# A change to a kernel

A Trainium2 kernel in raw Bass. Each change is traced through the code before it is run; then its result is given, and at the end why.

## The inputs

The reference program's inputs, by name, type and shape:

~~~text
x: float32 [3125, 128]
src: int32 [50000]
dst: int32 [50000]
edge_type_200: int32 [50000]
edge_type_8: int32 [50000]
edge_weight: float32 [50000]
node_type_8: int32 [3125]
L0_gnn_z: float32 [200, 128]
L0_gnn_Wc_w: float32 [256, 128]
L0_gnn_P_w: float32 [384, 128]
L0_gnn_y_w: float32 [128, 8]
L0_gnn_residual_weight: float32 [1]
L1_gnn_W: float32 [128, 128]
L1_gnn_att_src: float32 [4, 32]
L1_gnn_att_dst: float32 [4, 32]
L1_gnn_bias: float32 [128]
L1_gnn_gamma: float32 [128]
L1_gnn_beta: float32 [128]
L2_gnn_W: float32 [128, 128]
L2_gnn_a_src: float32 [1, 4, 32]
L2_gnn_a_dst: float32 [1, 4, 32]
L3_gnn_w_comp_k: float32 [8, 4]
L3_gnn_w_basis_k: float32 [4, 16384]
L3_gnn_w_comp_q: float32 [8, 4]
L3_gnn_w_basis_q: float32 [4, 16384]
L3_gnn_w_comp_v: float32 [8, 4]
L3_gnn_w_basis_v: float32 [4, 16384]
L3_gnn_w_comp_a: float32 [8, 4]
L3_gnn_w_basis_a: float32 [4, 16384]
L3_gnn_relation_pri: float32 [8, 8]
L3_gnn_relation_att: float32 [8, 8, 16, 16]
L3_gnn_relation_msg: float32 [8, 8, 16, 16]
L3_gnn_loop_weight: float32 [128, 128]
L3_gnn_bias: float32 [128]
~~~

## The kernel

This version passes the check below. Parts that the changes do not touch are left out, as marked.

~~~python
import numpy as np
import concourse.bass as bass
import concourse.mybir as mybir
from contextlib import ExitStack, contextmanager
F32 = mybir.dt.float32
BF16 = mybir.dt.bfloat16
I32 = mybir.dt.int32
ALU = mybir.AluOpType
ACT = mybir.ActivationFunctionType
AX = mybir.AxisListType
P = 128
N_NODES = 3125
N_EDGES = 50000
D = 128
WINDOWS = -(-N_NODES // P)
LAST_NODES = N_NODES - (WINDOWS - 1) * P
N_PAD = WINDOWS * P
EDGE_TILES = -(-N_EDGES // P)
GROUP = 4
RING = 4
USED_STEPS = EDGE_TILES + WINDOWS - 1
TRIPS = -(-USED_STEPS // (GROUP * RING))
# ... lines 23 to 28 stand in the diff
FULL_TILES = N_EDGES // P
TAIL = N_EDGES - FULL_TILES * P
LAST_ROWS = FULL_TILES - (IC - 1) * IP
# ... lines 32 to 34 left out
HALF_RELS = RELS // 2
TYPES = 8
BASES = 4
SLOPE = 0.2
GAT_ROW = D + 4
H8, H4 = 8, 4
# ... lines 41 to 45 left out
def unique(c, name):
    c.serial += 1
    return f"{name}_{c.serial}"
@contextmanager
def semaphore(nc, c, name):
    handle = nc.alloc_semaphore(unique(c, name))
    c.semaphores.append(handle)
    yield handle
# ... lines 54 to 58 left out
class Chain:
    def __init__(self, engine, sem):
        self.engine, self.sem, self.n = engine, sem, 0
    def __call__(self, instruction):
        self.n += 1
        instruction.then_inc(self.sem, 1)
        self.engine.wait_ge(self.sem, self.n)
def done(q):
    return q + 1 + RING
def before(q, ring=RING):
# ... lines 69 to 71 left out
def load_constants(nc, c, a):
    with semaphore(nc, c, "const_done") as const_done, semaphore(nc, c, "x_loaded") as x_loaded, \
            semaphore(nc, c, "vec_done") as vec_done, nc.sbuf_tensor(unique(c, "iota_i"), [P, 512], I32) as iota_i, \
            nc.sbuf_tensor(unique(c, "down_i"), [P, 2], I32) as down_i, nc.Block() as block:
        @block.gpsimd
        def _(pool):
            nc.gpsimd.memset(c.ident[:], 0.0).then_inc(const_done, 1)
            pool.wait_ge(const_done, 1)
            nc.gpsimd.affine_select(out=c.ident[:], in_=c.ident[:], compare_op=ALU.not_equal, fill=1.0, base=0,
                                    pattern=[[-1, P]], channel_multiplier=1).then_inc(const_done, 1)
            nc.gpsimd.iota(iota_i[:], pattern=[[1, 512]], base=0, channel_multiplier=0).then_inc(const_done, 1)
            nc.gpsimd.iota(down_i[:], pattern=[[HALF_RELS, 2]], base=0, channel_multiplier=1).then_inc(const_done, 1)
        @block.vector
        def _(dve):
            chain = Chain(dve, vec_done)
            chain(nc.vector.memset(c.x[:], 0.0))
            chain(nc.vector.memset(c.ones[:], 1.0))
            dve.wait_ge(const_done, 4)
            chain(nc.vector.tensor_copy(c.down[:], down_i[:]))
            chain(nc.vector.tensor_copy(c.ident_b[:], c.ident[:]))
            chain(nc.vector.tensor_copy(c.iota[:], iota_i[:]))
        @block.sync
        def _(sp):
            sp.wait_ge(vec_done, 1)
            whole = (WINDOWS - 1) * P
            sp.dma_start(c.x[:, 0:WINDOWS - 1, :], a["x"][0:whole, :].rearrange("(w n) d -> n w d", n=P)).then_inc(x_loaded, 16)
            sp.dma_start(c.x[0:LAST_NODES, WINDOWS - 1, :], a["x"][whole:N_NODES, :]).then_inc(x_loaded, 16)
            sp.wait_ge(x_loaded, 32)
def build_steps(nc, c, a):
    with ExitStack() as st:
        def sb(name, shape, dt=F32):
            return st.enter_context(nc.sbuf_tensor(unique(c, name), shape, dt))
# ... lines 104 to 110 left out
        after = sb("after", [IP, STEPS])
# ... lines 112 to 121 left out
        vec_done = st.enter_context(semaphore(nc, c, "vec_done"))
# ... lines 123 to 126 left out
        block = st.enter_context(nc.Block())
        sources = [(a["dst"], 0), (a["dst"], 1), (a["src"], 0), (a["edge_type_200"], 0), (a["edge_type_8"], 0)]
        @block.sync
        def _(sp):
            sp.wait_ge(cleared, 6)
            n = 0
            for k in range(6):
                source, off = (a["edge_weight"], 0) if k == 5 else sources[k]
                to = nat[:, 5] if k == 5 else nat_i[:, k]
                rows = (IC - 1) * IP
                sp.dma_start(to[:, 0:IC - 1, :],
                             source[off:off + rows * P].rearrange("(c p e) -> p c e", p=IP, e=P)).then_inc(loaded, 16)
                sp.dma_start(to[0:LAST_ROWS, IC - 1, :],
                             source[off + rows * P:off + FULL_TILES * P].rearrange("(p e) -> p e", e=P)).then_inc(loaded, 16)
# ... lines 141 to 145 left out
        def _(pool):
            nc.gpsimd.iota(tile_i[:], pattern=[[IP, IC]], base=0, channel_multiplier=1).then_inc(tiles_numbered, 1)
        @block.vector
        def _(dve):
# ... lines 150 to 191 left out
            dve.sem_inc(taken, 1)
# ... lines 193 to 212 left out
        def _(pe):
# ... lines 214 to 220 left out
            for k in range(NCH):
                for i in range(IC):
                    last = nc.tensor.matmul(c.banks[k // 4][0:CH, (k % 4) * P:(k % 4 + 1) * P],
                                            pick[:, i, k * CH:(k + 1) * CH], nat[:, 0, i, :],
                                            start=i == 0, stop=i == IC - 1)
            last.then_inc(by_chunk, 1)
            for k in range(2):
                for i in range(IC):
                    last = nc.tensor.matmul(c.banks[2 + k][0:H8, 0:STEPS], ends[:, k, i, :], pick[:, i, :],
# ... lines 230 to 239 stand in the diff
                for k in range(NCH):
                    last = nc.tensor.transpose(c.banks[b][0:CH, k * P:(k + 1) * P], source[:, k * CH:(k + 1) * CH], c.ident[:])
                last.then_inc(turned, 1)
        @block.vector
        def _(dve):
            nc.vector.memset(row_pad[:], -1.0).then_inc(copied, 1)
            for b in range(2):
                dve.wait_ge(turned, b + 1)
                nc.vector.tensor_copy(row_parts[:, b].rearrange("s k e -> s (k e)"), c.banks[b][0:CH, :]).then_inc(copied, 1)
        @block.sync
        def _(sp):
            sp.wait_ge(copied, 3)
# ... lines 252 to 258 stand in the diff
    chain(nc.vector.tensor_single_scalar(c.mean[:], c.mean[:], 1.0 / D, ALU.mult))
    chain(nc.vector.tensor_tensor(c.h[:], c.x[:], c.mean[:].unsqueeze(2).to_broadcast(wide), ALU.subtract))
    chain(nc.vector.tensor_tensor(c.wide_a[:], c.h[:], c.h[:], ALU.mult))
    chain(nc.vector.tensor_reduce(c.rstd[:], c.wide_a[:], AX.X, ALU.add))
# ... lines 263 to 265 left out
    chain(nc.vector.tensor_tensor(c.h[:], c.h[:], c.rstd[:].unsqueeze(2).to_broadcast(wide), ALU.mult))
    chain(nc.vector.tensor_single_scalar(c.h[:], c.h[:], 0.0, ALU.max))
def normalise(nc, c):
    with semaphore(nc, c, "stats_ready") as c.stats_ready, semaphore(nc, c, "root_ready") as c.root_ready, \
            semaphore(nc, c, "vec_done") as vec_done, nc.Block() as block:
        @block.vector
        def _(dve):
            layernorm(nc, c, Chain(dve, vec_done))
        @block.scalar
        def _(act):
            act.wait_ge(c.stats_ready, 1)
            nc.scalar.activation(c.rstd[:], c.rstd[:], ACT.Sqrt).then_inc(c.root_ready, 1)
def transpose_windows(nc, c, source, to):
    groups = -(-WINDOWS // 4)
    with semaphore(nc, c, "group_ready") as group_ready, semaphore(nc, c, "group_taken") as group_taken, nc.Block() as block:
        @block.tensor
        def _(pe):
            for g in range(groups):
                if g >= 4:
                    pe.wait_ge(group_taken, g - 3)
                for w in range(4 * g, min(4 * g + 4, WINDOWS)):
                    last = nc.tensor.transpose(c.banks[g % 4][:, (w % 4) * P:(w % 4 + 1) * P], source[:, w, :], c.ident[:])
                last.then_inc(group_ready, 1)
        @block.scalar
        def _(act):
            for g in range(groups):
                n = (min(4 * g + 4, WINDOWS) - 4 * g) * P
                act.wait_ge(group_ready, g + 1)
                nc.scalar.copy(to[:, 4 * g * P:4 * g * P + n], c.banks[g % 4][:, 0:n]).then_inc(group_taken, 1)
def project(nc, c, weights, width, to):
    with semaphore(nc, c, "window_ready") as window_ready, semaphore(nc, c, "window_taken") as window_taken, nc.Block() as block:
        @block.tensor
        def _(pe):
            for w in range(WINDOWS):
                if w >= 4:
                    pe.wait_ge(window_taken, w - 3)
                nc.tensor.matmul(c.banks[w % 4][:, 0:width], c.h_t[:, w * P:(w + 1) * P], weights,
                                 start=True, stop=True).then_inc(window_ready, 1)
        @block.scalar
        def _(act):
            for w in range(WINDOWS):
                act.wait_ge(window_ready, w + 1)
                nc.scalar.copy(to[:, w, 0:width], c.banks[w % 4][:, 0:width]).then_inc(window_taken, 1)
def split_three(nc, chain, value, parts, rest):
    chain(nc.vector.tensor_copy(parts[0], value))
    chain(nc.vector.tensor_tensor(rest, value, parts[0], ALU.subtract))
    chain(nc.vector.tensor_copy(parts[1], rest))
    chain(nc.vector.tensor_tensor(rest, rest, parts[1], ALU.subtract))
    chain(nc.vector.tensor_copy(parts[2], rest))
def edge_softmax(nc, c, heads):
    hd = heads
    with ExitStack() as st:
# ... lines 318 to 324 left out
        vec_done = st.enter_context(semaphore(nc, c, "vec_done"))
        turned = st.enter_context(semaphore(nc, c, "logits_turned"))
# ... lines 327 to 334 left out
        block = st.enter_context(nc.Block())
# ... lines 336 to 339 left out
        def _(pe):
            pe.wait_ge(masked, 1)
            for k in range(NCH):
# ... lines 343 to 346 left out
                last.then_inc(turned, 1)
# ... lines 348 to 367 left out
        def _(dve):
            chain = Chain(dve, vec_done)
            nc.vector.tensor_tensor(c.logits[:, 0:hd, :], c.logits[:, 0:hd, :],
                                    c.outside[:].unsqueeze(1).to_broadcast([P, hd, STEPS]), ALU.add).then_inc(masked, 1)
            for k in range(NCH):
                dve.wait_ge(turned, k + 1)
# ... lines 374 to 403 left out
            dve.sem_inc(maxima, 1)
# ... lines 405 to 410 left out
        def _(act):
            for h in range(hd):
                act.wait_ge(args, h + 1)
                nc.scalar.activation(c.shares[:, :, h], c.logits[:, h, :], ACT.Exp)
# ... lines 415 to 419 left out
    _, windows = nc.values_load_multi_w_load_instructions(
        c.window_i[0:1, bass.ds(q * GROUP, GROUP)], engines=[engine.engine], min_val=0, max_val=WINDOWS - 1,
        skip_runtime_bounds_check_because="build_steps clamps every window to 0..WINDOWS - 1")
    return windows
def pass_b(nc, c, heads):
    width = D + 2 * heads
    with ExitStack() as st:
        def sb(name, shape, dt=F32):
            return st.enter_context(nc.sbuf_tensor(unique(c, name), shape, dt))
# ... lines 429 to 432 left out
        parts = [sb(f"part{k}", [P, RING, GROUP, width], BF16) for k in range(3)]
# ... lines 434 to 447 left out
        block = st.enter_context(nc.Block())
# ... lines 449 to 451 left out
        def _(sp):
            with sp.Fori(0, TRIPS) as t:
                for g in range(RING):
                    q = t * RING + g
                    sp.wait_ge(weighted_ready, q + 1)
                    sp.dma_start(values[:, g].rearrange("p u d -> p (u d)"),
                                 c.stash[:, bass.ds(q * (GROUP * D), GROUP * D)]).then_inc(values_in[g], 16)
        @block.gpsimd
        def _(pool):
            pool.sem_inc(part2_ready, RING)
            with pool.Fori(0, TRIPS) as t:
                for g in range(RING):
                    q = t * RING + g
                    pool.wait_ge(part1_ready, done(q))
                    pool.sem_inc(issue, 1)
                    nc.gpsimd.tensor_tensor(parts[2][:, g], rest[:, g], parts[1][:, g], ALU.subtract).then_inc(part2_ready, 1)
# ... lines 468 to 543 left out
def attention(nc, c, heads, pass_a):
    with nc.sbuf_tensor(unique(c, c.layer + "_logits"), [P, heads, STEPS], F32) as c.logits:
        pass_a()
        with nc.sbuf_tensor(unique(c, c.layer + "_shares"), [P, STEPS, 2 * heads], F32) as c.shares:
# ... lines 548 to 556 left out
def compare_row(nc, c, to, row, half=0):
    return nc.vector.tensor_scalar(to, row, c.down[0:to.shape[0], half:half + 1], None, ALU.is_equal)
def pass_a_gat(nc, c, table, parts, weighted):
    with ExitStack() as st:
        def sb(name, shape, dt=F32):
            return st.enter_context(nc.sbuf_tensor(unique(c, name), shape, dt))
        rows = sb("rows", [P, RING, GROUP, GAT_ROW])
# ... lines 564 to 576 left out
        block = st.enter_context(nc.Block())
        @block.gpsimd
        def _(pool):
            with pool.Fori(0, TRIPS) as t:
                for g in range(RING):
# ... lines 582 to 585 left out
                    pool.sem_inc(issue, 1)
                    gather_group(nc, rows, g, table, idx, gathered[g])
        @block.sync
        def _(sp):
            for g in range(RING):
                sp.sem_inc(stored[g], 16)
            with sp.Fori(0, TRIPS) as t:
# ... lines 593 to 596 left out
                for g in range(RING):
                    q = t * RING + g
                    sp.wait_ge(gathered[g], t * (16 * GROUP) + 16 * GROUP)
                    sp.sem_inc(issue, 1)
                    sp.dma_start(c.stash[:, bass.ds(q * (GROUP * D), GROUP * D)].rearrange("p (u d) -> p u d", d=D),
                                 rows[:, g, :, 0:D]).then_inc(stored[g], 16)
# ... lines 603 to 605 left out
        def _(dve):
            for sem in (logits_out, onehot_ready, dst_summed):
                dve.sem_inc(sem, RING)
            nc.vector.tensor_copy(idx[:], c.idx_src[:, 0:RING * GROUP]).then_inc(idx_ready, RING)
            with dve.Fori(0, TRIPS) as t:
# ... lines 611 to 615 left out
                for g in range(RING):
# ... lines 617 to 621 left out
                    nc.vector.tensor_reduce(dst_term[:, g], c.banks[g][:, 0:GROUP * 3 * H4].rearrange("p (u k h) -> p u h k", k=3, h=H4),
                                            AX.X, ALU.add).then_inc(dst_summed, 1)
# ... lines 624 to 628 left out
        def _(pe):
            pe.sem_inc(fetched, RING)
# ... lines 631 to 641 left out
def pass_a_hgt(nc, c, table, parts):
    with ExitStack() as st:
        def sb(name, shape, dt=F32):
            return st.enter_context(nc.sbuf_tensor(unique(c, name), shape, dt))
        rows = sb("rows", [P, RING, GROUP, 2 * D])
# ... lines 647 to 649 left out
        product = sb("product", [P, 2, GROUP, D])
# ... lines 651 to 661 left out
        block = st.enter_context(nc.Block())
        @block.gpsimd
        def _(pool):
            with pool.Fori(0, TRIPS) as t:
                for g in range(RING):
# ... lines 667 to 670 left out
                    pool.sem_inc(issue, 1)
                    gather_group(nc, rows, g, table, idx, gathered[g])
        @block.sync
        def _(sp):
            for g in range(RING):
                sp.sem_inc(stored[g], 16)
            with sp.Fori(0, TRIPS) as t:
# ... lines 678 to 681 left out
                for g in range(RING):
                    q = t * RING + g
                    sp.wait_ge(gathered[g], t * (16 * GROUP) + 16 * GROUP)
                    sp.sem_inc(issue, 1)
                    sp.dma_start(c.stash[:, bass.ds(q * (GROUP * D), GROUP * D)].rearrange("p (u d) -> p u d", d=D),
                                 rows[:, g, :, D:2 * D]).then_inc(stored[g], 16)
# ... lines 688 to 690 left out
        def _(dve):
            for sem in (product_ready, scores_ready, scores_out, onehot_ready):
                dve.sem_inc(sem, RING)
            nc.vector.tensor_copy(idx[:], c.idx_typed[:, 0:RING * GROUP]).then_inc(idx_ready, RING)
            with dve.Fori(0, TRIPS) as t:
# ... lines 696 to 700 left out
                for g in range(RING):
# ... lines 702 to 712 left out
                    nc.vector.tensor_reduce(scores[:, g % 2].rearrange("p u h -> p (u h)"),
                                            product[:, g % 2].rearrange("p u (h k) -> p (u h) k", h=H8),
                                            AX.X, ALU.add).then_inc(scores_ready, 1)
# ... lines 716 to 719 left out
        def _(pe):
            pe.sem_inc(fetched, RING)
# ... lines 722 to 732 left out
def pass_a_relational(nc, c, table, z_parts, dst_parts, y_w, rel_count):
    with ExitStack() as st:
        def sb(name, shape, dt=F32):
            return st.enter_context(nc.sbuf_tensor(unique(c, name), shape, dt))
        rows = sb("rows", [P, RING, GROUP, 2 * D])
# ... lines 738 to 762 left out
        block = st.enter_context(nc.Block())
        pre_banks, value_banks, count_banks, logit_banks = (c.banks[k:k + 2] for k in (0, 2, 4, 6))
        @block.gpsimd
        def _(pool):
            with pool.Fori(0, TRIPS) as t:
                for g in range(RING):
# ... lines 769 to 772 left out
                    pool.sem_inc(issue, 1)
                    gather_group(nc, rows, g, table, idx, gathered[g])
        @block.sync
        def _(sp):
            for g in range(RING):
                sp.sem_inc(stored[g], 16)
            def load(q, g):
# ... lines 780 to 785 stand in the diff
                for g in range(RING):
                    q = t * RING + g
                    load(q + 2, (g + 2) % RING)
                    sp.wait_ge(values_ready, done(q))
                    sp.sem_inc(issue, 1)
# ... lines 791 to 797 left out
        def _(dve):
            nc.vector.memset(rel_count[:], 0.0).then_inc(cleared, 1)
            for sem in (values_ready, hots_ready, leaky_ready):
                dve.sem_inc(sem, RING)
            dve.sem_inc(added, 2 * GROUP)
# ... lines 803 to 844 left out
        def _(pe):
            for sem in (pre_ready, rel_values, counted, scored):
                pe.sem_inc(sem, RING)
# ... lines 848 to 883 left out
        def _(act):
            act.sem_inc(logits_out, RING)
            act.sem_inc(sloped_ready, RING)
            with act.Fori(0, TRIPS) as t:
                for g in range(RING):
# ... lines 889 to 893 left out
                    act.sem_inc(issue, 1)
                    nc.scalar.copy(c.logits[:, :, bass.ds(q * GROUP, GROUP)],
                                   logit_banks[g % 2][:, 0:GROUP * H8].rearrange("p (u h) -> p h u", h=H8)).then_inc(logits_out, 1)
def relation_sums(nc, c, rel_count, z_rows, to):
    with nc.sbuf_tensor(unique(c, "count_t"), [HALF_RELS, 2, 2, P], F32) as count_t, \
            semaphore(nc, c, "counts_turned") as turned, semaphore(nc, c, "counts_copied") as copied, \
# ... lines 900 to 904 left out
        def _(pe):
            def turn(w):
                if w >= 2:
                    pe.wait_ge(copied, w - 1)
# ... lines 909 to 911 left out
                last.then_inc(turned, 1)
            turn(0)
            for w in range(WINDOWS):
                if w + 1 < WINDOWS:
                    turn(w + 1)
                pe.wait_ge(copied, w + 1)
# ... lines 918 to 924 left out
        def _(act):
            for w in range(WINDOWS):
                act.wait_ge(turned, w + 1)
                if w >= 2:
                    act.wait_ge(window_ready, w - 1)
                nc.scalar.copy(count_t[:, w % 2].rearrange("p b n -> p (b n)"), turned_bank(w)).then_inc(copied, 1)
        @block.vector
        def _(dve):
            for w in range(WINDOWS):
                dve.wait_ge(window_ready, w + 1)
                nc.vector.tensor_copy(to[:, w, :], c.banks[4 + w % 4][:, 0:2 * D]).then_inc(window_taken, 1)
def layer0(nc, c, a):
    wide, per_head = [P, WINDOWS, D], [P, WINDOWS, H8, D // H8]
    normalise(nc, c)
    with ExitStack() as st:
        def sb(name, shape, dt=F32):
            return st.enter_context(nc.sbuf_tensor(unique(c, name), shape, dt))
# ... lines 942 to 945 left out
        with ExitStack() as inner:
            def sbi(name, shape, dt=F32):
                return inner.enter_context(nc.sbuf_tensor(unique(c, name), shape, dt))
            parts = [sbi(f"dst_part{k}", [P, WINDOWS, D], BF16) for k in range(3)]
            z_parts = [sbi(f"z_part{k}", [HALF_RELS, 2, 2 * D], BF16) for k in range(3)]
            with ExitStack() as pre:
# ... lines 952 to 959 left out
                with semaphore(nc, c, "weights_in") as weights_in, nc.Block() as block:
                    @block.sync
                    def _(sp):
                        for to, source in ((w_node[:, 0], a["L0_gnn_P_w"][D:2 * D, :]), (w_node[:, 1], a["L0_gnn_Wc_w"][0:D, :]),
                                           (w_node[:, 2], a["L0_gnn_P_w"][0:D, :]), (w_rel[:, 0], a["L0_gnn_P_w"][2 * D:3 * D, :]),
                                           (w_rel[:, 1], a["L0_gnn_Wc_w"][D:2 * D, :]), (y_w[:], a["L0_gnn_y_w"]),
                                           (z[:], a["L0_gnn_z"].rearrange("(b r) d -> r b d", b=2))):
                            sp.dma_start(to, source).then_inc(weights_in, 16)
                        sp.wait_ge(weights_in, 16 * 7)
                transpose_windows(nc, c, c.h, c.h_t)
                project(nc, c, w_node[:].rearrange("p k d -> p (k d)"), 3 * D, proj)
                with semaphore(nc, c, "z_turned") as z_turned, semaphore(nc, c, "z_t_ready") as z_t_ready, \
                        semaphore(nc, c, "z_projected") as z_projected, semaphore(nc, c, "z_rows_ready") as z_rows_ready, \
                        semaphore(nc, c, "vec_done") as vec_done, semaphore(nc, c, "tables_out") as tables_out, nc.Block() as block:
# ... lines 974 to 984 left out
                    def _(act):
                        act.wait_ge(z_turned, 1)
                        nc.scalar.copy(z_t[:], c.banks[0][:, 0:RELS]).then_inc(z_t_ready, 1)
                        act.wait_ge(z_projected, 1)
                        for b in range(2):
                            nc.scalar.copy(z_rows[:, b, 0:2 * D], c.banks[1 + b][0:100, 0:2 * D]).then_inc(z_rows_ready, 1)
                    @block.vector
                    def _(dve):
                        chain = Chain(dve, vec_done)
                        split_three(nc, chain, proj[:, :, 2 * D:3 * D], [p[:] for p in parts], c.wide_a[:])
                        dve.wait_ge(z_rows_ready, 2)
                        split_three(nc, chain, z_rows[:], [p[:] for p in z_parts],
                                    c.wide_a[0:HALF_RELS, 0:4, :].rearrange("p (b k) d -> p b (k d)", b=2))
                    @block.sync
                    def _(sp):
                        for k, (table, lo, hi) in enumerate(((c.rel_src_table, 0, 2 * D), (c.rel_dst_table, 2 * D, 3 * D))):
                            sp.dma_start(table.rearrange("(w n) d -> n w d", n=P), proj[:, :, lo:hi]).then_inc(tables_out, 16)
                        sp.wait_ge(tables_out, 32)
            attention(nc, c, H8, lambda: pass_a_relational(nc, c, c.rel_src_table, z_parts, parts, y_w[:], rel_count))
        with ExitStack() as fin:
# ... lines 1005 to 1014 left out
            with semaphore(nc, c, "terms_in") as terms_in, semaphore(nc, c, "vec_done") as vec_done, nc.Block() as block:
                @block.sync
                def _(sp):
                    sp.dma_start(src_terms[:], c.rel_src_table.rearrange("(w n) d -> n w d", n=P)).then_inc(terms_in, 16)
                    sp.dma_start(dst_term[:], c.rel_dst_table.rearrange("(w n) d -> n w d", n=P)).then_inc(terms_in, 16)
                    sp.dma_start(resid[:], a["L0_gnn_residual_weight"].partition_broadcast(P)).then_inc(terms_in, 16)
                    sp.wait_ge(terms_in, 48)
# ... lines 1022 to 1037 left out
            with semaphore(nc, c, "self_scored") as self_scored, semaphore(nc, c, "args_ready") as args_ready, \
                    semaphore(nc, c, "exps_ready") as exps_ready, semaphore(nc, c, "vec_done") as vec_done, nc.Block() as block:
# ... lines 1040 to 1042 left out
                def _(pe):
                    for w in range(WINDOWS):
                        last = nc.tensor.matmul(c.banks[0][:, w * H8:(w + 1) * H8], c.h_t[:, w * P:(w + 1) * P], y_w[:],
                                                start=True, stop=True)
                    last.then_inc(self_scored, 1)
                @block.scalar
                def _(act):
                    act.wait_ge(args_ready, 1)
                    nc.scalar.activation(f[:], f[:], ACT.Exp)
                    nc.scalar.activation(g[:], g[:], ACT.Exp).then_inc(exps_ready, 1)
                @block.vector
                def _(dve):
# ... lines 1055 to 1075 left out
                    out = c.wide_a
# ... lines 1077 to 1080 left out
                    chain(nc.vector.tensor_tensor(out[:], out[:], deg[:, :, 1:2].to_broadcast(wide), ALU.mult))
                    chain(nc.vector.tensor_tensor(out[:], out[:], c.h[:], ALU.add))
                    chain(nc.vector.tensor_tensor(c.x[:], c.x[:], out[:], ALU.add))
# ... lines 1084 to 1094 stand in the diff
                sp.dma_start(att[:, 0, :], att_src.partition_broadcast(P)).then_inc(weights_in, 16)
                sp.dma_start(att[:, 1, :], att_dst.partition_broadcast(P)).then_inc(weights_in, 16)
                sp.wait_ge(weights_in, 48)
            @block.tensor
            def _(pe):
                pe.wait_ge(weights_in, 48)
# ... lines 1101 to 1126 stand in the diff
        @block.vector
        def _(dve):
            chain = Chain(dve, vec_done)
            lg = c.logits[:, 0:H4, :]
            chain(nc.vector.scalar_tensor_tensor(lg, lg, SLOPE, lg, ALU.mult, ALU.max))
            if weighted:
                chain(nc.vector.tensor_tensor(lg, lg, c.weight[:].unsqueeze(1).to_broadcast([P, H4, STEPS]), ALU.mult))
def scale_heads(nc, chain, v, by, heads):
    v4 = v.rearrange("p w (h k) -> p w h k", h=heads)
    for w in range(WINDOWS):
        last = nc.vector.tensor_tensor(v4[:, w], v4[:, w],
                                       by[:, w, :].unsqueeze(2).to_broadcast([P, heads, D // heads]), ALU.mult)
    chain(last)
def layer1(nc, c, a):
    wide = [P, WINDOWS, D]
# ... lines 1142 to 1149 stand in the diff
        stat = sb("stat", [P, 2, D])
        c.h_t = sb("h_t", [D, N_PAD])
        c.acc = sb("acc", [P, WINDOWS, D + 2 * H4])
        gat_node_phase(nc, c, a["L1_gnn_W"], False, a["L1_gnn_att_src"].rearrange("h k -> (h k)"),
                       a["L1_gnn_att_dst"].rearrange("h k -> (h k)"), rows, a_dst, parts)
        attention(nc, c, H4, lambda: pass_a_gat(nc, c, c.gat_table, parts, weighted=False))
        with semaphore(nc, c, "vecs_in") as vecs_in, semaphore(nc, c, "args_ready") as args_ready, \
                semaphore(nc, c, "exps_ready") as exps_ready, semaphore(nc, c, "vec_done") as vec_done, \
                semaphore(nc, c, "sums_wanted") as sums_wanted, semaphore(nc, c, "sums_ready") as sums_ready, \
                semaphore(nc, c, "var_ready") as var_ready, semaphore(nc, c, "dev_ready") as dev_ready, nc.Block() as block:
# ... lines 1160 to 1162 left out
            def _(sp):
                for k, v in enumerate((a["L1_gnn_bias"], a["L1_gnn_gamma"], a["L1_gnn_beta"])):
                    sp.dma_start(vecs[:, k, :], v.partition_broadcast(P)).then_inc(vecs_in, 16)
                sp.wait_ge(vecs_in, 48)
# ... lines 1167 to 1181 left out
                nc.scalar.activation(stat[:, 1, :], stat[:, 1, :], ACT.Sqrt).then_inc(dev_ready, 1)
                act.wait_ge(args_ready, 2)
                nc.scalar.activation(c.h[:], c.h[:], ACT.Exp).then_inc(exps_ready, 1)
# ... lines 1185 to 1191 stand in the diff
                chain(nc.vector.tensor_tensor(top[:], m_e[:], self_e[:], ALU.max))
                chain(nc.vector.tensor_tensor(f[:], m_e[:], top[:], ALU.subtract))
                nc.vector.tensor_tensor(g[:], self_e[:], top[:], ALU.subtract).then_inc(args_ready, 1)
                dve.wait_ge(exps_ready, 1)
                chain(nc.vector.tensor_tensor(top[:], c.acc[:, :, D:D + H4], f[:], ALU.mult))
# ... lines 1197 to 1205 left out
                nc.vector.tensor_tensor(out[:], out[:], vecs[:, 0:1, :].to_broadcast(wide), ALU.add).then_inc(sums_wanted, 1)
# ... lines 1207 to 1216 left out
                chain(nc.vector.tensor_tensor(out[:], out[:], stat[:, 1:2, :].to_broadcast(wide), ALU.mult))
                chain(nc.vector.tensor_tensor(out[:], out[:], vecs[:, 2:3, :].to_broadcast(wide), ALU.add))
# ... lines 1219 to 1221 left out
                chain(nc.vector.scalar_tensor_tensor(c.x[:], c.h[:], -1.0, out[:], ALU.add, ALU.add))
def layer2(nc, c, a):
# ... lines 1224 to 1231 stand in the diff
        c.acc = sb("acc", [P, WINDOWS, D + 2 * H4])
        gat_node_phase(nc, c, a["L2_gnn_W"], True, a["L2_gnn_a_src"].rearrange("o h k -> (o h k)"),
                       a["L2_gnn_a_dst"].rearrange("o h k -> (o h k)"), rows, a_dst, parts)
        attention(nc, c, H4, lambda: pass_a_gat(nc, c, c.gat_table, parts, weighted=True))
        with semaphore(nc, c, "args_ready") as args_ready, semaphore(nc, c, "exps_ready") as exps_ready, \
                semaphore(nc, c, "vec_done") as vec_done, nc.Block() as block:
            @block.scalar
            def _(act):
                act.wait_ge(args_ready, 1)
                nc.scalar.activation(f[:], f[:], ACT.Exp).then_inc(exps_ready, 1)
# ... lines 1242 to 1262 left out
def typed_projections(nc, c, basis, coef, jobs):
    many = len(jobs)
    with semaphore(nc, c, "bases_projected") as projected, semaphore(nc, c, "base_added") as base_added, nc.Block() as block:
# ... lines 1266 to 1268 left out
        def _(pe):
            for w in range(WINDOWS):
                for m, (k, _to) in enumerate(jobs):
                    n = w * many + m
                    if n >= 8:
                        pe.wait_ge(base_added, after_base((n - 8) // many, BASES - 1, (n - 8) % many))
                    nc.tensor.matmul(c.banks[n % 8], c.h_t[:, w * P:(w + 1) * P], basis[:, k].rearrange("i b o -> i (b o)"),
                                     start=True, stop=True).then_inc(projected, 1)
# ... lines 1277 to 1290 left out
def layer3(nc, c, a):
    with ExitStack() as st:
        def sb(name, shape, dt=F32):
            return st.enter_context(nc.sbuf_tensor(unique(c, name), shape, dt))
# ... lines 1295 to 1301 left out
        with ExitStack() as inner:
            def sbi(name, shape, dt=F32):
                return inner.enter_context(nc.sbuf_tensor(unique(c, name), shape, dt))
            parts = [sbi(f"dst_part{k}", [P, WINDOWS, D], BF16) for k in range(3)]
            with ExitStack() as pre:
# ... lines 1307 to 1312 left out
                with ExitStack() as load:
# ... lines 1314 to 1319 left out
                    product = sbl("product", [P, WINDOWS, 4, BASES])
                    pri = sbl("pri", [P, TYPES, H8])
                    with semaphore(nc, c, "cleared") as cleared, semaphore(nc, c, "loaded") as loaded, \
                            semaphore(nc, c, "types_ready") as types_ready, semaphore(nc, c, "types_turned") as types_turned, \
                            semaphore(nc, c, "vec_done") as vec_done, nc.Block() as block:
# ... lines 1325 to 1350 left out
                        def _(pe):
                            pe.wait_ge(types_ready, 1)
                            nc.tensor.transpose(c.banks[0][:, 0:WINDOWS], type_row[:], c.ident[0:WINDOWS, 0:WINDOWS]).then_inc(types_turned, 1)
                        @block.vector
                        def _(dve):
# ... lines 1356 to 1363 left out
                            node_coefficients(nc, c, chain, comp, mask, product, coef)
                            chain(nc.vector.tensor_single_scalar(pri[:], pri[:], (D // H8) ** -0.5, ALU.mult))
                            for ty in range(TYPES):
                                b4 = blocks[0][:, ty, :].rearrange("p (h k) -> p h k", h=H8)
                                chain(nc.vector.tensor_tensor(b4, b4, pri[:, ty, :].unsqueeze(2).to_broadcast([P, H8, D // H8]),
                                                              ALU.mult))
# ... lines 1370 to 1384 stand in the diff
                        def _(pe):
                            for w in range(WINDOWS):
                                for q, (k, g) in enumerate(quads):
# ... lines 1388 to 1393 left out
                        def _(act):
                            for w in range(WINDOWS):
                                if w >= 2:
                                    act.wait_ge(rows_out[w % 2], 16 * (w // 2))
                                for g in range(2):
                                    act.wait_ge(half_ready, 4 * w + g + 1)
                                    nc.scalar.copy(ring[:, w % 2, 4 * g:4 * g + 4, 0, :],
                                                   c.banks[(w % 2) * 4 + g][:, :].rearrange("p (t d) -> p t d", t=4)
# ... lines 1402 to 1407 stand in the diff
                                for g in range(2):
                                    dve.wait_ge(half_ready, 4 * w + 2 + g + 1)
# ... lines 1410 to 1415 stand in the diff
                                sp.wait_ge(half_taken, 2 * w + 2)
                                sp.wait_ge(half_taken_dve, 2 * w + 2)
                                sp.dma_start(c.typed_table[w * P * TYPES:(w + 1) * P * TYPES, :].rearrange("(n t) d -> n (t d)", t=TYPES),
                                             ring[:, w % 2].rearrange("p t k d -> p (t k d)")).then_inc(rows_out[w % 2], 16)
                            sp.wait_ge(rows_out[0], 16 * ((WINDOWS + 1) // 2))
                            sp.wait_ge(rows_out[1], 16 * (WINDOWS // 2))
            c.acc = sbi("acc", [P, WINDOWS, D + 2 * H8])
            attention(nc, c, H8, lambda: pass_a_hgt(nc, c, c.typed_table, parts))
            with ExitStack() as fin:
                hgt_output(nc, c, fin, basis, coef, loop_w, bias)
def hgt_output(nc, c, fin, basis, coef, loop_w, bias):
# ... lines 1427 to 1429 left out
    with semaphore(nc, c, "vec_done") as vec_done, nc.Block() as block:
        @block.vector
        def _(dve):
            chain = Chain(dve, vec_done)
            chain(nc.vector.tensor_single_scalar(rden[:], c.acc[:, :, D:D + H8], 1e-30, ALU.max))
            chain(nc.vector.reciprocal(rden[:], rden[:]))
            scale_heads(nc, chain, c.acc[:, :, 0:D], rden, H8)
            chain(nc.vector.tensor_copy(c.h[:], c.acc[:, :, 0:D]))
    transpose_windows(nc, c, c.h, c.h_t)
    typed_projections(nc, c, basis, coef, [(3, c.wide_a)])
    with semaphore(nc, c, "vec_done") as vec_done, nc.Block() as block:
        @block.vector
        def _(dve):
            chain = Chain(dve, vec_done)
            o = c.wide_a
            chain(nc.vector.tensor_tensor(o[:], o[:], loop_term[:], ALU.add))
            chain(nc.vector.tensor_tensor(o[:], o[:], bias[:].unsqueeze(1).to_broadcast([P, WINDOWS, D]), ALU.add))
            chain(nc.vector.scalar_tensor_tensor(c.x[:], o[:], 0.0, c.x[:], ALU.max, ALU.add))
def store_output(nc, c, out):
    with semaphore(nc, c, "out_stored") as out_stored, nc.Block() as block:
        @block.sync
        def _(sp):
            whole = (WINDOWS - 1) * P
            sp.dma_start(out[0:whole, :].rearrange("(w n) d -> n w d", n=P), c.x[:, 0:WINDOWS - 1, :]).then_inc(out_stored, 16)
            sp.dma_start(out[whole:N_NODES, :], c.x[0:LAST_NODES, WINDOWS - 1, :]).then_inc(out_stored, 16)
            sp.wait_ge(out_stored, 32)
def build_program(nc, a, out, layers=4):
    c = State()
    with ExitStack() as st:
        def sb(name, shape, dt=F32):
            return st.enter_context(nc.sbuf_tensor(unique(c, name), shape, dt))
        c.psum = st.enter_context(nc.psum_tensor("psum", [P, 8, 512], F32))
        c.banks = [c.psum[:, k, :] for k in range(8)]
        c.x = sb("x_nodes", [P, WINDOWS, D])
        c.h = sb("h_nodes", [P, WINDOWS, D])
        c.wide_a = sb("wide_a", [P, WINDOWS, D])
# ... lines 1466 to 1480 left out
        c.border = sb("border", [CH, NCH, P + 1])
        c.not_first = sb("not_first", [CH, NCH, P])
        c.not_last = sb("not_last", [CH, NCH, P])
# ... lines 1484 to 1489 stand in the diff
        build_steps(nc, c, a)
        store_edge_rows(nc, c)
# ... lines 1492 to 1494 left out
        c.gat_table = nc.dram_tensor("gat_table", [N_PAD, GAT_ROW], F32, kind="Internal").ap()
# ... lines 1496 to 1518 left out
~~~

## The check

Each version is built for the chip and then run in the instruction-level simulator with its race detector on. The run must end, and the outputs must be finite and agree with the reference within bounds. A version can fail by a data race, a semaphore race, a deadlock, NaN or inf, wrong values, a read of memory that it has not written, or a refusal by the build. The simulator fills memory that was never written with NaN and refuses most reads of bytes that still belong to an earlier tile.

## Change 1, to the kernel above

~~~diff
--- before.py
+++ after.py
@@ -23,6 +23,7 @@
 STEPS = TRIPS * GROUP * RING
 CH = 104
 NCH = STEPS // CH
+SPLIT_WINDOWS = 3
 assert NCH * CH == STEPS
 IC = 4
 IP = 98
@@ -230,10 +231,8 @@
                                             start=i == 0, stop=i == IC - 1)
             last.then_inc(by_chunk, 1)
 def store_edge_rows(nc, c):
-    with nc.sbuf_tensor(unique(c, "row_parts"), [CH, 2, NCH, P], BF16) as row_parts, \
-            nc.sbuf_tensor(unique(c, "row_pad"), [2 * GROUP, P], BF16) as row_pad, \
-            semaphore(nc, c, "turned") as turned, semaphore(nc, c, "copied") as copied, \
-            semaphore(nc, c, "rows_out") as rows_out, nc.Block() as block:
+    row_parts, row_pad, rows_out = c.row_parts, c.row_pad, c.edge_rows_out
+    with semaphore(nc, c, "turned") as turned, semaphore(nc, c, "copied") as copied, nc.Block() as block:
         @block.tensor
         def _(pe):
             for b, source in enumerate((c.dst_local, c.relation)):
@@ -252,7 +251,6 @@
             for b, rows in enumerate((c.dst_rows, c.relation_rows)):
                 sp.dma_start(rows[0:STEPS * P].rearrange("(k s e) -> s k e", k=NCH, e=P), row_parts[:, b]).then_inc(rows_out, 16)
                 sp.dma_start(rows[STEPS * P:(STEPS + 2 * GROUP) * P].rearrange("(s e) -> s e", e=P), row_pad[:]).then_inc(rows_out, 16)
-            sp.wait_ge(rows_out, 64)
 def layernorm(nc, c, chain):
     wide = [P, WINDOWS, D]
     chain(nc.vector.tensor_reduce(c.mean[:], c.x[:], AX.X, ALU.add))
@@ -780,6 +778,7 @@
                 sp.wait_ge(hots_ready, before(q))
                 for b, source in enumerate((c.dst_rows, c.relation_rows)):
                     load_row(c, sp, edge_row[:, g, b], source, q).then_inc(row_in[g], 16)
+            sp.wait_ge(c.edge_rows_out, 64)
             load(0, 0)
             load(1, 1)
             with sp.Fori(0, TRIPS) as t:
@@ -1084,11 +1083,12 @@
 def gat_node_phase(nc, c, weights, transpose_weights, att_src, att_dst, rows, a_dst, parts):
     with ExitStack() as st:
         w_in = st.enter_context(nc.sbuf_tensor(unique(c, "w_in"), [D, D], F32))
-        w_use = st.enter_context(nc.sbuf_tensor(unique(c, "w_use"), [D, D], F32))
+        w_use = st.enter_context(nc.sbuf_tensor(unique(c, "w_use"), [D, D + 2 * H4], F32))
+        product = st.enter_context(nc.sbuf_tensor(unique(c, "product"), [D, 2, D], F32))
         att = st.enter_context(nc.sbuf_tensor(unique(c, "att"), [P, 2, D], F32))
         normalise(nc, c)
         with semaphore(nc, c, "weights_in") as weights_in, semaphore(nc, c, "w_turned") as w_turned, \
-                semaphore(nc, c, "w_done") as w_done, nc.Block() as block:
+                semaphore(nc, c, "vec_done") as vec_done, nc.Block() as block:
             @block.sync
             def _(sp):
                 sp.dma_start(w_in[:], weights).then_inc(weights_in, 16)
@@ -1101,26 +1101,21 @@
                 nc.tensor.transpose(c.banks[0][:, 0:D], w_in[:], c.ident[:]).then_inc(w_turned, 1)
             @block.vector
             def _(dve):
+                chain = Chain(dve, vec_done)
                 dve.wait_ge(w_turned, 1)
-                nc.vector.tensor_copy(w_use[:], c.banks[0][:, 0:D] if transpose_weights else w_in[:])
+                chain(nc.vector.tensor_copy(w_use[:, 0:D], c.banks[0][:, 0:D] if transpose_weights else w_in[:]))
+                chain(nc.vector.tensor_tensor(product[:], w_use[:, 0:D].unsqueeze(1).to_broadcast([D, 2, D]), att[:], ALU.mult))
+                nc.vector.tensor_reduce(w_use[:, D:D + 2 * H4], product[:].rearrange("p a (h k) -> p (a h) k", h=H4), AX.X, ALU.add)
         transpose_windows(nc, c, c.h, c.h_t)
-        project(nc, c, w_use[:], D, rows)
-        with semaphore(nc, c, "vec_done") as vec_done, semaphore(nc, c, "rows_ready") as rows_ready, \
-                semaphore(nc, c, "table_out") as table_out, nc.Block() as block:
+        project(nc, c, w_use[:], D + 2 * H4, rows)
+        with semaphore(nc, c, "vec_done") as vec_done, semaphore(nc, c, "table_out") as table_out, nc.Block() as block:
             @block.vector
             def _(dve):
-                chain = Chain(dve, vec_done)
-                for k, to in ((0, rows[:, :, D:D + H4]), (1, a_dst[:])):
-                    chain(nc.vector.tensor_tensor(c.wide_a[:], rows[:, :, 0:D],
-                                                  att[:, k:k + 1, :].to_broadcast([P, WINDOWS, D]), ALU.mult))
-                    chain(nc.vector.tensor_reduce(to, c.wide_a[:].rearrange("p w (h k) -> p w h k", h=H4), AX.X, ALU.add))
-                    if k == 0:
-                        dve.sem_inc(rows_ready, 1)
-                split_three(nc, chain, a_dst[:], [parts[:, :, k * H4:(k + 1) * H4] for k in range(3)], c.wide_a[:, :, 0:H4])
+                split_three(nc, Chain(dve, vec_done), a_dst, [parts[:, :, k * H4:(k + 1) * H4] for k in range(3)],
+                            c.wide_a[:, :, 0:H4])
             @block.sync
             def _(sp):
-                sp.wait_ge(rows_ready, 1)
-                sp.dma_start(c.gat_table.rearrange("(w n) d -> n w d", n=P), rows[:]).then_inc(table_out, 16)
+                sp.dma_start(c.gat_table.rearrange("(w n) d -> n w d", n=P), rows[:, :, 0:GAT_ROW]).then_inc(table_out, 16)
                 sp.wait_ge(table_out, 16)
 def gat_logits(nc, c, weighted):
     with semaphore(nc, c, "vec_done") as vec_done, nc.Block() as block:
@@ -1142,8 +1137,8 @@
     with ExitStack() as st:
         def sb(name, shape, dt=F32):
             return st.enter_context(nc.sbuf_tensor(unique(c, name), shape, dt))
-        rows = sb("gat_rows", [P, WINDOWS, GAT_ROW])
-        a_dst = sb("a_dst", [P, WINDOWS, H4])
+        rows = sb("gat_rows", [P, WINDOWS, GAT_ROW + H4])
+        a_dst = rows[:, :, GAT_ROW:GAT_ROW + H4]
         parts = sb("dst_parts", [P, WINDOWS, 3 * H4], BF16)
         small = [sb(f"small{k}", [P, WINDOWS, H4]) for k in range(5)]
         vecs = sb("vecs", [P, 3, D])
@@ -1185,7 +1180,7 @@
             @block.vector
             def _(dve):
                 chain = Chain(dve, vec_done)
-                chain(nc.vector.tensor_tensor(self_e[:], a_dst[:], rows[:, :, D:D + H4], ALU.add))
+                chain(nc.vector.tensor_tensor(self_e[:], a_dst, rows[:, :, D:D + H4], ALU.add))
                 chain(nc.vector.scalar_tensor_tensor(self_e[:], self_e[:], SLOPE, self_e[:], ALU.mult, ALU.max))
                 chain(nc.vector.tensor_scalar(m_e[:], c.acc[:, :, D:D + H4], 0.5, -BIG, ALU.is_lt, ALU.mult))
                 chain(nc.vector.tensor_tensor(m_e[:], m_e[:], c.acc[:, :, D + H4:D + 2 * H4], ALU.add))
@@ -1224,8 +1219,8 @@
     with ExitStack() as st:
         def sb(name, shape, dt=F32):
             return st.enter_context(nc.sbuf_tensor(unique(c, name), shape, dt))
-        rows = sb("gat_rows", [P, WINDOWS, GAT_ROW])
-        a_dst = sb("a_dst", [P, WINDOWS, H4])
+        rows = sb("gat_rows", [P, WINDOWS, GAT_ROW + H4])
+        a_dst = rows[:, :, GAT_ROW:GAT_ROW + H4]
         parts = sb("dst_parts", [P, WINDOWS, 3 * H4], BF16)
         f = sb("f", [P, WINDOWS, H4])
         c.h_t = sb("h_t", [D, N_PAD])
@@ -1370,15 +1365,12 @@
                 typed_projections(nc, c, basis, coef, [(0, keys), (1, values), (2, c.h)])
                 transpose_windows(nc, c, keys, k_t)
                 transpose_windows(nc, c, values, v_t)
-                with semaphore(nc, c, "vec_done") as vec_done, nc.Block() as block:
-                    @block.vector
-                    def _(dve):
-                        split_three(nc, Chain(dve, vec_done), c.h[:], [p[:] for p in parts], c.wide_a[:])
                 with ExitStack() as tab:
                     ring = tab.enter_context(nc.sbuf_tensor(unique(c, "ring"), [P, 2, TYPES, 2, D], F32))
                     with semaphore(nc, c, "half_ready") as half_ready, semaphore(nc, c, "half_taken") as half_taken, \
                             semaphore(nc, c, "half_taken_dve") as half_taken_dve, \
-                            semaphore(nc, c, "rows_out0") as rows_out0, semaphore(nc, c, "rows_out1") as rows_out1, nc.Block() as block:
+                            semaphore(nc, c, "rows_out0") as rows_out0, semaphore(nc, c, "rows_out1") as rows_out1, \
+                            semaphore(nc, c, "vec_done") as vec_done, nc.Block() as block:
                         rows_out = [rows_out0, rows_out1]
                         quads = [(k, g) for k in range(2) for g in range(2)]
                         @block.tensor
@@ -1402,6 +1394,7 @@
                                                    ).then_inc(half_taken, 1)
                         @block.vector
                         def _(dve):
+                            chain = Chain(dve, vec_done)
                             for w in range(WINDOWS):
                                 if w >= 2:
                                     dve.wait_ge(rows_out[w % 2], 16 * (w // 2))
@@ -1410,6 +1403,9 @@
                                     nc.vector.tensor_copy(ring[:, w % 2, 4 * g:4 * g + 4, 1, :],
                                                           c.banks[(w % 2) * 4 + 2 + g][:, :].rearrange("p (t d) -> p t d", t=4)
                                                           ).then_inc(half_taken_dve, 1)
+                                if w % SPLIT_WINDOWS == 0:
+                                    these = slice(w, min(w + SPLIT_WINDOWS, WINDOWS))
+                                    split_three(nc, chain, c.h[:, these, :], [p[:, these, :] for p in parts], c.wide_a[:, these, :])
                         @block.sync
                         def _(sp):
                             for w in range(WINDOWS):
@@ -1484,6 +1480,9 @@
         c.new_dst = sb("new_dst", [H8, STEPS + 1])
         c.stop_forward = sb("stop_forward", [H8, STEPS])
         c.stop_backward = sb("stop_backward", [H8, STEPS])
+        c.row_parts = sb("row_parts", [CH, 2, NCH, P], BF16)
+        c.row_pad = sb("row_pad", [2 * GROUP, P], BF16)
+        c.edge_rows_out = nc.alloc_semaphore("edge_rows_out")
         c.dst_rows = nc.dram_tensor("dst_rows", [(STEPS + 2 * GROUP) * P], BF16, kind="Internal").ap()
         c.relation_rows = nc.dram_tensor("relation_rows", [(STEPS + 2 * GROUP) * P], BF16, kind="Internal").ap()
         load_constants(nc, c, a)
~~~

### Trace

1. The diff, in order.
 - Constants: adds `SPLIT_WINDOWS = 3`.
 - `store_edge_rows`: `row_parts`, `row_pad` and the completion semaphore become members of `c`. The final `sp.wait_ge(rows_out, 64)` goes.
 - `pass_a_relational`: SP gains `sp.wait_ge(c.edge_rows_out, 64)` before `load(0, 0)`.
 - `gat_node_phase`: `w_use` becomes [128, 136], `product` [128, 2, 128] is new, and `w_done` is replaced by `vec_done`. DVE folds the attention vectors into eight weight columns, and `project` runs at width 136. The old per-node multiply and reduce and `rows_ready` go. The table store takes columns 0:132.
 - `layer1`, `layer2`: `rows` widens to 136 and `a_dst` becomes the view 132:136.
 - `layer3`: the split of `c.h` into `parts` moves into the table loop on DVE, three windows at a time.
 - `build_program`: allocates the two buffers and the semaphore.

2. Edge rows, producer side. SP waits `copied >= 3`. The increments are the `row_pad` memset and two `row_parts` copies, so both sources are complete before any store. Four DMAs follow, each adding 16, for 64 in total. Can the value 64 be met before all have landed? Only these four increment this semaphore in the printed code, and 64 is their full sum. The Trainium skill's DMA page says a completion count is meaningful only when full, and this wait takes the full one.

3. Edge rows, source lifetime. Could the bytes be reused while the stores are in flight? `c.row_parts` and `c.row_pad` are entered on the stack of `build_program`, before `build_steps` runs, and every other allocation therefore sits outside them. The names are created before `store_edge_rows` reads them. No printed line writes them again. Early release, the natural danger of dropping the wait, does not occur.

4. Edge rows, consumer side. `load` reads `c.dst_rows` and `c.relation_rows` on SP. The new wait stands at the level of `def load`, after the definition and ahead of `load(0, 0)`, so the first load follows it, and so do the loop's `load(q + 2, ...)` calls. Between the store and this point, the printed parts of `layer0` touch `rel_src_table`, `rel_dst_table` and weights, not the row arrays. `pass_b` and the later GAT and HGT passes follow this pass, and `attention` calls `pass_a()` first. The loading lines there are left out, but they come after SP has passed the wait and after later blocks.

5. Could a clear hit `edge_rows_out` while increments are pending? It is obtained by `nc.alloc_semaphore` directly and is not appended to `c.semaphores`. If the unprinted lines clear that list, this handle is not in it. It starts at zero for the one run and is waited on once. The tail of `build_program` is left out, so nothing further can be read there.

6. Space for these: USED_STEPS = 391 + 25 - 1 = 415, TRIPS = 26, STEPS = 416, NCH = 4. `row_parts` is 2*4*128*2 = 2048 bytes and `row_pad` 256 bytes, so 2304 bytes become permanent. The total cannot be formed from the printed lines. This stays a small residual risk; in layer 3 `ring` alone is 2*8*2*128*4 = 16384 bytes.

7. GAT weights, ordering. The three loads add 48 and PE waits for 48 before its transpose increments `w_turned`. DVE waits `w_turned >= 1`. So `w_in`, `att` and bank 0 are all complete when DVE starts, `att` included, through PE's wait. The copy to `w_use[:, 0:D]` is chained, the multiply that reads it is chained, and the reduce then reads `product`. The skill's warning that DVE program order does not make a read-after-write safe is met by the two waits. The reduce itself carries no increment; its reader is PE in `project`, two block boundaries later, with the whole of `transpose_windows` between.

8. GAT weights, shapes. `w_use[:, 0:D].unsqueeze(1)` is [128,1,128], broadcast to [128,2,128], matching `att[:]`. The rearrangement "p a (h k) -> p (a h) k" with h=4, k=32 has strides 128 for a and 32 for h, which merge since 4*32 = 128. It gives [128,8,32], reduced to eight columns at 128:136. All operands are SBUF fp32 starting at partition 0, so no quadrant mismatch arises.

9. Is the algebra the same? Row value: sum over i of h[i]*W[i,j]. The old logit summed that times att[j] over the 32 columns of a head. The new column holds the sum over j of W[i,j]*att[j], and the matmul sums over i. The result is equal up to fp32 rounding. The transposed case of layer 2 uses bank 0's contents before the product, so the orientation agrees with the projection. With a=0 the source term lands in 128:132, read as `rows[:, :, D:D + H4]`. With a=1 the destination term lands in 132:136, which is exactly GAT_ROW:GAT_ROW+H4.

10. `project` at 136: each bank receives 136*4 = 544 bytes of 2048. For w=0..3 banks 0..3 are free, w=4 waits `window_taken >= 1`, and w=24 waits 21, releasing bank 0 of window 20. ScalarE copies 0:136 for every window and all 128 partitions, so no column of `rows` is unwritten.

11. Table block: SP stores columns 0:132 with no `rows_ready` wait. Who writes them? Only `project`'s ScalarE copies, in the preceding block. DVE now merely reads 132:136 and writes `parts` and `c.wide_a`, so it shares no written byte with the DMA. The removed wait guarded a DVE write that has itself gone. The last split copy is chained and `table_out` is awaited.

12. `a_dst` as an AP: printed uses are `split_three(..., a_dst, ...)` and the `self_e` add, both without `[:]`. Layer 2's lines 1242 to 1262 are left out; a full slice of an AP would also be legal. `rows` outlives both uses on the layer's stack.

13. Layer 3 split coverage: w = 0 gives windows 0:3, w = 3 gives 3:6, w = 12 gives 12:15, w = 21 gives 21:24, and w = 24 gives 24:25. All 25 windows are covered once. The five operations are chained with one counter, so waits grow 5 per group to 45 over nine groups.

14. Does the moved split collide with the table loop? It reads `c.h`, written in an earlier block by `typed_projections`, and writes `parts` and `c.wide_a`. PE reads operands whose lines are unseen. If an operand such as `v_t` lay in `wide_a`, the old split would have destroyed it before this loop, since it ran after both transposes; the same holds for `parts`. ScalarE, DVE and SP touch `ring` and banks only.

15. Can the extra DVE work stall the ring for ever? For each w, `half_taken_dve` is incremented before the split starts, and the split waits on `vec_done` alone, which DVE raises itself. SP's waits 2*w+2 are already satisfiable: 2 at w=0, 50 at w=24. At w=2 DVE waits `rows_out[0] >= 16`, which depends only on window 0's copies. No cycle forms.

16. Weighing. No fault was followed to a failure. The riskiest new access is the read of `c.dst_rows` and `c.relation_rows` after stores left in flight across blocks; `sp.wait_ge(c.edge_rows_out, 64)` ahead of `load(0, 0)` closes it, and the permanent buffers protect the sources. What remains is the uncounted space of 2304 bytes and the unprinted tail. The forecast is that the version passes.

Verdict before the run: it passes the check (chance of passing: 88 in 100).

### Result

The version passed the check.

## Why change 1 passed

A near version read memory that it had not written, or went out of bounds:

~~~text
RuntimeError: Attempt to read data for sbuf tensor dst_part0_382 (id: 172) accessed memory that's potentially conflicting with
  - h_t_288 (line 1221, 
~~~

From that version to this one:

~~~diff
--- before.py
+++ after.py
@@ -1404,5 +1404,5 @@
                                                           c.banks[(w % 2) * 4 + 2 + g][:, :].rearrange("p (t d) -> p t d", t=4)
                                                           ).then_inc(half_taken_dve, 1)
-                                if g == 0 and w % SPLIT_WINDOWS == 0:
+                                if w % SPLIT_WINDOWS == 0:
                                     these = slice(w, min(w + SPLIT_WINDOWS, WINDOWS))
                                     split_three(nc, chain, c.h[:, these, :], [p[:, these, :] for p in parts], c.wide_a[:, these, :])
~~~

The change removes the block that split `c.h[:]` into all of `parts` at once. That makes the new call in the table loop, `split_three(nc, chain, c.h[:, these, :], [p[:, these, :] for p in parts], c.wide_a[:, these, :])`, the only printed writer of layer 3's `dst_part` buffers before `pass_a_hgt` takes them. By the code, `if w % SPLIT_WINDOWS == 0:` stands after the inner `for g in range(2):`, inside the `w` loop. With 25 windows and a step of 3 it fires at 0, 3, up to 24. Eight slices of three windows and one of a single window cover every window once.

The near version tested `g == 0 and w % SPLIT_WINDOWS == 0` at that place. After the inner loop Python leaves `g` at 1, so the test failed for every `w`, and no split was emitted. Its message names a read of `dst_part0_382` over bytes that belonged to `h_t_288`, an earlier tensor. That matches a part buffer that was allocated and never filled. The message does not print the reading instruction; a read in `pass_a_hgt` is likely. The deciding rule is the checker's: it refuses most reads of bytes of an earlier tile before they are rewritten.

Ordering also holds: `Chain` waits after each of the five operations, and the block ends before `attention` starts.

The trace in hindsight. Step 13 decided it: it counted the slices 0:3 to 24:25 and found all 25 windows covered, in nine groups and 45 chained operations, which recounts correctly. It did not remark that the guard stands outside the `g` loop, the point on which the near version failed. Step 14 is false in "ScalarE, DVE and SP touch `ring` and banks only": SP also writes `c.typed_table`, and DVE also runs the split on `c.h`, `parts` and `c.wide_a`. Its conclusion stands. Steps 4, 5, 12 and 14 rested partly on left-out lines, and step 6 left the space total open. The result settles these for the build and the simulator, space included; behaviour on a chip was not run.

To carry over. When a whole-buffer write is moved into a loop in slices, check at build time that its guard really fires, including the value a finished inner Python loop leaves in its variable, and that the slices cover every index the later readers use.
